# A change to a kernel

A Trainium2 kernel in raw Bass. Each change is traced through the code before it is run; then its result is given, and at the end why.

## The kernel

This version passes the check below. Parts that the changes do not touch are left out, as marked.

~~~python
import concourse.bass as bass
from concourse import mybir
from contextlib import ExitStack
import itertools
ALU = mybir.AluOpType
ACT = mybir.ActivationFunctionType
AX = mybir.AxisListType
F32 = mybir.dt.float32
F32R = mybir.dt.float32r
BF16 = mybir.dt.bfloat16
I32 = mybir.dt.int32
P = 128
TOK = 4096
D = 256
KD = D // P
TILE = 512
SUB = TILE // P
TILES = TOK // TILE
E = 16
TOP_K = 4
# ... lines 21 to 41 left out
HEADS = 16
HD = D // HEADS
SEQ = 1024
BATCH = TOK // SEQ
QT = SEQ // P
VW = 32
BIG = -1e30
QUAD = P // VW
QUADS = HEADS // QUAD
SPLIT = 3
# ... lines 52 to 66 left out
def load_rows_y(pool, u, y_sb, y_used, y_loaded, y_dram):
# ... lines 68 to 70 left out
    rows = y_dram[u * P * TOP_K:(u + 1) * P * TOP_K, :].rearrange("(p k) d -> p k d", k=TOP_K)
    pool.dma_start(y_sb[:, r, :, :], rows).then_inc(y_loaded[r], 16)
def add_pair(dve, u, xs, y_sb, y_loaded, cw_at, add_step, y_used):
# ... lines 74 to 76 left out
    for k in range(TOP_K):
        for s in range(2):
# ... lines 79 to 81 left out
            last = dve.scalar_tensor_tensor(out=row, in0=y_sb[:, (u + s) % ring, k, :], scalar=cw_at[:, u + s, k:k + 1], in1=row,
                                            op0=ALU.mult, op1=ALU.add)
            last.then_inc(add_step if k < TOP_K - 1 else y_used, 1)
def project_phase(nc, name, before, x_in, w_qkv, b_qkv, q_dram, k_dram, v_sb, stack0, first_loaded, consts, combine=None, lookup=None):
# ... lines 86 to 92 stand in the diff
        def sb(n, shape, dt=F32):
            return ctx.enter_context(nc.sbuf_tensor(f"{name}_{n}", shape, dt))
        def ps(n, shape, dt=F32):
            return ctx.enter_context(nc.psum_tensor(f"{name}_{n}", shape, dt))
        used = PhaseSemaphores(nc)
        def sem(n):
            return used.new(f"{name}_{n}")
# ... lines 100 to 108 left out
        rstd = sb("rstd", [P, 2, SUB])
        shift = sb("shift", [P, 2, SUB])
# ... lines 111 to 117 stand in the diff
            bv_parts = sb("bv_parts", [1, 2, D], F32R)
            ones = sb("ones", [1, P], F32R)
            bv_hi_ready = sem("bv_hi_ready")
# ... lines 121 to 127 stand in the diff
        w_hi_ready = sem("w_hi_ready")
        w_ready = sem("w_ready")
        ones_ready = sem("ones_ready")
# ... lines 131 to 142 left out
        rest_ready = sem("rest_ready")
        second_ready = sem("second_ready")
        parts_ready = sem("parts_ready")
        qk_stored = [sem("qk_stored0"), sem("qk_stored1")]
        v_full = sem("v_full")
        v_ready = sem("v_ready")
        if combine:
# ... lines 150 to 152 left out
            y_used = sem("y_used")
            add_step = sem("add_step")
# ... lines 155 to 161 stand in the diff
            TAIL = INTER - (CHUNKS - 1) * P
            WIDE = CHUNKS * 3 * D
# ... lines 164 to 184 stand in the diff
            found_ready = sem("found_ready")
            found_stored = [sem("found_stored0"), sem("found_stored1")]
        x_in_v = x_in.rearrange("(t s p) d -> t p s d", p=P, s=SUB)
        v_v = v_sb[:, :].rearrange("p (b h k w) -> p b h k w", b=BATCH, h=HEADS, k=QT)
        def x_complete(engine, t):
            engine.wait_ge(x_loaded[t % RX], 16 * (t // RX + 1))
# ... lines 191 to 197 stand in the diff
            return w[:, n, :, :].rearrange("p k (m d h) -> p (k m) d h", d=HD, h=HEADS // KD) if n < 2 else w[:, n, :, :]
        def by_dim(w, n):
            return w[:, n, :, :].rearrange("p k (m h d) -> p (k m) d h", d=HD, h=HEADS // KD) if n < 2 else w[:, n, :, :]
        with nc.Block() as block:
            @block.sync
            def _(sp):
# ... lines 204 to 209 left out
                def load_idx(c):
                    slot = idx_int[:, idx_slot(c), :]
# ... lines 212 to 219 stand in the diff
                        sp.dma_start(slot[:, 2 * D:3 * D], idx[2][c * P:(c + 1) * P, :]).then_inc(loaded, 16)
                    else:
                        sp.wait_ge(idx_padded, 1)
                        for m in range(2):
# ... lines 224 to 235 stand in the diff
                for t in range(1, RX):
                    load_x(t)
                if biased:
                    for n in range(2):
                        for m in range(KD):
                            some = b_qkv[n][m * P:(m + 1) * P].rearrange("(h d) -> d h", d=HD)
                            sp.dma_start(b_col[:, 2 * n + m:2 * n + m + 1], some, allow_slow_non_contiguous=True).then_inc(b_loaded, 16)
# ... lines 243 to 250 stand in the diff
                        x_complete(sp, t)
                        sp.dma_start(x_out_v[t, :, :, :], x_sb[:, t % RX, :, :]).then_inc(x_stored[t % RX], 16)
                    if lookup:
# ... lines 254 to 258 left out
                    for m in range(4):
                        dram = (q_dram, k_dram)[m // 2]
                        sp.wait_ge(parts_ready, t * 4 + m + 1)
                        sp.dma_start(dram[t // 2, m % KD, :, :, (t % 2) * TILE:(t % 2 + 1) * TILE].rearrange("l r t -> r l t"),
# ... lines 263 to 268 stand in the diff
                    for r in range(2):
                        sp.wait_ge(found_stored[r], 16 * len(range(r, PIECES, 2)))
# ... lines 271 to 276 left out
            def _(pool):
                def rstd_of(n):
# ... lines 279 to 285 left out
                    pool.wait_ge(rstd_ready, n + 1)
                    pool.wait_ge(minus_ready, n + 1)
# ... lines 288 to 306 stand in the diff
                    for n, (a, b) in enumerate(pairs):
                        last = pe.matmul(out, a, b, start=(n == 0), stop=(n == len(pairs) - 1))
                    return last
                def x_turn(n, kd):
                    use = KD * n + kd
                    pe.wait_ge(xn_ready, n + 1)
                    if use >= TB:
                        pe.wait_ge(t_free, use - TB + 1)
# ... lines 315 to 317 left out
                def project(t, m):
                    if t:
                        pe.wait_ge(rest_ready, (t - 1) * 4 + m + 1)
                    n, cols = m // 2, slice((m % 2) * P, (m % 2 + 1) * P)
                    pairs = []
                    for kd in range(KD):
                        pairs += [(w_hi[:, n, kd, cols], xT_hi[:, t % 2, kd, :]), (w_hi[:, n, kd, cols], xT_lo[:, t % 2, kd, :]),
# ... lines 325 to 332 stand in the diff
                        for kd in range(KD):
                            pairs += [(xT_hi[:, t % 2, kd, toks], w_hi[:, 2, kd, :]), (xT_hi[:, t % 2, kd, toks], w_lo[:, 2, kd, :]),
# ... lines 335 to 365 stand in the diff
                for t in range(TILES):
                    pe.wait_ge(t_free, KD * t + KD)
# ... lines 368 to 383 left out
            def _(act):
                def copy_part(out, m, ps_):
                    if biased:
                        return act.activation(out, ps_, ACT.Identity, bias=b_col[:, m:m + 1])
                    return act.activation(out, ps_, ACT.Copy)
                def first(t, m):
                    act.wait_ge(qk_full, 4 * t + m + 1)
                    if t >= 2:
                        act.wait_ge(qk_stored[t % 2], 64 * (t // 2))
# ... lines 393 to 404 stand in the diff
                    if n >= 2:
# ... lines 406 to 410 left out
                def x_hi(n, kd):
# ... lines 412 to 473 stand in the diff
                    dve.wait_ge(x_loaded[t % RX], 16 * (t // RX + 1))
                    add_pair(dve, t * SUB + 2 * pair, x_sb[:, t % RX, 2 * pair:2 * pair + 2, :], y_sb, y_loaded, cw_at, add_step, y_used)
                def find_moments(n):
# ... lines 477 to 487 left out
                    dve.tensor_scalar(minus[:, :], moments[:, :, 0], -1.0, None, ALU.mult).then_inc(minus_ready, 1)
                def x_lo(n, kd):
                    dve.wait_ge(xh_ready, KD * n + kd + 1)
                    dve.tensor_tensor(xT_lo[:, n % 2, kd, :], t_ps[:, (KD * n + kd) % TB, :], xT_hi[:, n % 2, kd, :].bitcast(F32),
# ... lines 492 to 523 stand in the diff
                        dve.wait_ge(lut_step, 2 * l - 1)
                        dve.tensor_tensor(lut_rest[:, l - 1, :], lut_rest[:, l - 2, :] if l > 1 else lut_row[:, :], lut_part[:, l - 1, :],
                                          ALU.subtract).then_inc(lut_step, 1)
# ... lines 527 to 596 stand in the diff
TURN_AFTER = 2
STEPS = [(half, j) for half in range(2) for j in range((half + 1) * SUB)]
def step_queries(half, j):
    first = max(half * TILE, j * P)
# ... lines 601 to 606 left out
    last = [0] * banks
# ... lines 608 to 631 left out
def load_stack(sp, n, q_dram, k_dram, q_to, k_to, loaded):
    b, quad = divmod(n, QUADS)
    q_v, k_v = (x[b, quad // 2, :, :, :].rearrange("l (d q h) t -> (l d) q (h t)", d=HD, h=QUAD)[:, quad % 2, :] for x in (q_dram, k_dram))
    for at, ql, kl, count in STACK:
        to = slice(at * HD, (at + count) * HD)
        sp.dma_start(q_to[to, :, :], q_v[ql * HD:(ql + count) * HD, :]).then_inc(loaded, 16)
        sp.dma_start(k_to[to, :, :], k_v[kl * HD:(kl + count) * HD, :]).then_inc(loaded, 16)
def heads_phase(nc, name, before, q_dram, k_dram, v_sb, stack0, first_loaded, o_dram, inv_dram, x_in, x_out, w_o, b_o, consts):
    ident, identb = consts["ident"], consts["identb"]
    R = 3
    NQ = BATCH * QUADS
    UNITS = QUAD * QT
    PIECES = QUAD * len(STEPS)
# ... lines 645 to 647 left out
    DEPTH = 6 * HD
    ROWS = DEPTH + SPLIT
# ... lines 650 to 654 left out
    biased = b_o is not None
# ... lines 656 to 669 left out
    with ExitStack() as ctx:
        def sb(n, shape, dt=F32):
            return ctx.enter_context(nc.sbuf_tensor(f"{name}_{n}", shape, dt))
        def ps(n, shape, dt=F32):
            return ctx.enter_context(nc.psum_tensor(f"{name}_{n}", shape, dt))
        used = PhaseSemaphores(nc)
        def sem(n):
            return used.new(f"{name}_{n}")
# ... lines 678 to 705 left out
        ones_ready = sem("ones_ready")
# ... lines 707 to 711 left out
        parts_ready = sem("parts_ready")
# ... lines 713 to 730 left out
        own_ready = sem("own_ready")
# ... lines 732 to 898 left out
                def normalise(t, kd):
                    pool.wait_ge(rows_loaded[t % RS][kd], 16 * (t // RS + 1))
                    pool.wait_ge(inv_loaded[t % RB][kd], 16 * (t // RB + 1))
                    rows = rows_of(t)[:, kd, :]
                    pool.tensor_tensor(rows, rows, inv_all[:, t % RB, kd, :], ALU.mult).then_inc(early_ready, 1)
# ... lines 904 to 1064 left out
                def normalise(t, kd):
                    dve.wait_ge(rows_loaded[t % RS][kd], 16 * (t // RS + 1))
                    dve.wait_ge(inv_loaded[t % RB][kd], 16 * (t // RB + 1))
                    rows = rows_of(t)[:, kd, :]
                    dve.tensor_tensor(rows, rows, inv_all[:, t % RB, kd, :], ALU.mult).then_inc(late_ready, 1)
# ... lines 1070 to 1152 left out
    def sb(n, shape, dt=F32):
        return ctx.enter_context(nc.sbuf_tensor(n, shape, dt))
    ident = sb("ident", [P, P])
    identb = sb("identb", [P, P], BF16)
# ... lines 1157 to 1174 left out
    ident, eps, neg_half = consts["ident"], consts["eps"], consts["neg_half"]
# ... lines 1176 to 1189 left out
        def sb(n, shape, dt=F32):
            return ctx.enter_context(nc.sbuf_tensor(f"{name}_{n}", shape, dt))
        def ps(n, shape, dt=F32):
            return ctx.enter_context(nc.psum_tensor(f"{name}_{n}", shape, dt))
        used = PhaseSemaphores(nc)
        def sem(n):
            return used.new(f"{name}_{n}")
# ... lines 1197 to 1207 left out
        gate = sb("gate", [P, 2, TILE])
# ... lines 1209 to 1232 left out
        ones = sb("ones", [P, P], BF16)
# ... lines 1234 to 1385 left out
                def rstd_of(n):
                    pool.wait_ge(moments_done, n + 1)
                    pool.tensor_tensor(var_eps[:, :], moments[:, :, 1], eps[:, :], ALU.add).then_inc(var_done, 1)
                    pool.wait_ge(var_done, n + 1)
                    pool.tensor_tensor(rstd[:, :], var_eps[:, :], neg_half[:, :], ALU.pow).then_inc(rstd_ready, 1)
# ... lines 1391 to 1433 left out
                def chain(out, pairs, start, stop):
                    for n, (a, b) in enumerate(pairs):
                        last = pe.matmul(out, a, b, start=(start and n == 0), stop=(stop and n == len(pairs) - 1))
                    return last
# ... lines 1438 to 1531 left out
                def x_hi(n, kd):
                    act.wait_ge(t_full, TURN["x", n, kd] + 1)
                    act.activation(xT_hi[:, n % 2, kd, :], t_ps[:, :], ACT.Copy).then_inc(xh_ready, 1)
# ... lines 1535 to 1591 left out
                def x_lo(n, kd):
                    dve.wait_ge(xh_ready, KD * n + kd + 1)
                    dve.tensor_tensor(xT_lo[:, n % 2, kd, :], t_ps[:, :], xT_hi[:, n % 2, kd, :].bitcast(F32), ALU.subtract)\
                       .then_inc(t_free, 1)
# ... lines 1596 to 1794 left out
    ident = consts["ident"]
# ... lines 1796 to 1799 left out
    RI = 2 * AHEAD
    PE_ENGINE, SP_ENGINE, ACT_ENGINE = mybir.EngineType.PE, mybir.EngineType.SP, mybir.EngineType.Activation
    with ExitStack() as ctx:
        def sb(n, shape, dt=F32):
            return ctx.enter_context(nc.sbuf_tensor(f"{name}_{n}", shape, dt))
        def ps(n, shape, dt=F32):
            return ctx.enter_context(nc.psum_tensor(f"{name}_{n}", shape, dt))
        used = PhaseSemaphores(nc)
        def sem(n):
            return used.new(f"{name}_{n}")
# ... lines 1810 to 1812 left out
        gate = sb("gate", [P, 2, P])
# ... lines 1814 to 1913 left out
                def x_hi(s):
                    act.wait_ge(x_full, s + 1)
                    if s >= RH:
                        act.wait_ge(gu_full, s - RH + 1)
                    act.activation(xT_hi[:, s % RH, :, :].rearrange("p k t -> p (k t)"), xT_ps[:, s % 2, 0:D], ACT.Copy).then_inc(xh_ready, 1)
# ... lines 1919 to 1950 left out
                def x_lo(s):
                    dve.wait_ge(xh_ready, s + 1)
                    dve.tensor_tensor(xT_lo[:, s % RH, :, :].rearrange("p k t -> p (k t)"), xT_ps[:, s % 2, 0:D],
                                      xT_hi[:, s % RH, :, :].rearrange("p k t -> p (k t)").bitcast(F32), ALU.subtract).then_inc(xl_ready, 1)
# ... lines 1955 to 1985 left out
def lut_phase(nc, name, before, x_in, x_out, w_dram, inter, consts, combine=None):
    ident, eps, neg_half = consts["ident"], consts["eps"], consts["neg_half"]
    NC = -(-inter // P)
    FULL = NC - 1
    HALF = P // 2
# ... lines 1991 to 1997 left out
    with ExitStack() as ctx:
        def sb(n, shape, dt=F32):
            return ctx.enter_context(nc.sbuf_tensor(f"{name}_{n}", shape, dt))
        def ps(n, shape, dt=F32):
            return ctx.enter_context(nc.psum_tensor(f"{name}_{n}", shape, dt))
        used = PhaseSemaphores(nc)
        def sem(n):
            return used.new(f"{name}_{n}")
# ... lines 2006 to 2018 left out
        gate = sb("gate", [P, 2, TILE])
# ... lines 2020 to 2061 left out
        with nc.Block() as block:
# ... lines 2063 to 2096 left out
                def gather(u):
                    load_rows_y(pool, u, y_sb, y_used, y_loaded, y_dram)
# ... lines 2099 to 2108 left out
                def chain(out, pairs, start, stop):
                    for n, (a, b) in enumerate(pairs):
                        last = pe.matmul(out, a, b, start=(start and n == 0), stop=(stop and n == len(pairs) - 1))
                    return last
# ... lines 2113 to 2176 left out
            def _(act):
# ... lines 2178 to 2185 left out
                def x_hi(n, kd):
                    act.wait_ge(t_full, TURN["x", n, kd] + 1)
                    act.activation(xT_hi[:, n % 2, kd, :], t_ps[:, :], ACT.Copy).then_inc(xh_ready, 1)
# ... lines 2189 to 2204 left out
                def split_hi(c):
                    act.wait_ge(raw_loaded[c], 16)
                    act.activation(w_hi[:, c, :], w_raw[:, c, :], ACT.Copy).then_inc(w_hi_ready, 1)
# ... lines 2208 to 2229 left out
            def _(dve):
                def combine_rows(t, pair):
                    dve.wait_ge(x_loaded[t % RX], 16 * (t // RX + 1))
                    add_pair(dve, t * SUB + 2 * pair, x_sb[:, t % RX, 2 * pair:2 * pair + 2, :], y_sb, y_loaded, cw_at, add_step, y_used)
                def find_moments(n):
# ... lines 2235 to 2247 left out
                    dve.tensor_scalar(minus[:, :], moments[:, :, 0], -1.0, None, ALU.mult).then_inc(minus_ready, 1)
                def x_lo(n, kd):
                    dve.wait_ge(xh_ready, KD * n + kd + 1)
                    dve.tensor_tensor(xT_lo[:, n % 2, kd, :], t_ps[:, :], xT_hi[:, n % 2, kd, :].bitcast(F32), ALU.subtract)\
                       .then_inc(t_free, 1)
                def product(g):
# ... lines 2254 to 2260 left out
                    up = u_ps[:, g % 2, :] if c < FULL else g_ps[lower, g % 2, :]
                    dve.scalar_tensor_tensor(out=hid[rows, g % 2, :], in0=gate[rows, g % 2, :], scalar=GAIN, in1=up,
                                             op0=ALU.mult, op1=ALU.mult).then_inc(hid_ready, 1)
                def hidden_lo(g):
                    rows = rows_of(g % NC)
# ... lines 2266 to 2277 left out
                def split_lo(c):
                    dve.wait_ge(w_hi_ready, c + 1)
                    dve.tensor_tensor(w_lo[:, c, :], w_raw[:, c, :], w_hi[:, c, :].bitcast(F32), ALU.subtract).then_inc(w_ready, 1)
# ... lines 2281 to 2313 left out
def attention_phase(nc, name, before, x_in, x_out, q_dram, k_dram, o_dram, inv_dram, w_qkv, b_qkv, w_o, b_o, consts, combine=None, lookup=None):
    with ExitStack() as ctx:
        v_sb = ctx.enter_context(nc.sbuf_tensor(f"{name}_v_sb", [P, BATCH * HEADS * QT * VW], F32))
# ... lines 2317 to 2322 left out
def macaron(nc, t, out):
    def dram(name, shape, dt=F32):
        return nc.dram_tensor(name, shape, dt, kind="Internal").ap()
    INTER = t["L1_ffn_gate_idx"].shape[1]
    CHUNKS = -(-INTER // P)
    x1, x2, x4, x5 = (dram(f"x{n}", [TOK, D]) for n in (1, 2, 4, 5))
    x_mid = dram("x_mid", [TOK, D])
    q_dram = dram("q_dram", [BATCH, KD, SPLIT, P, SEQ], BF16)
    k_dram = dram("k_dram", [BATCH, KD, SPLIT, P, SEQ], BF16)
# ... lines 2332 to 2343 stand in the diff
        rows_at = ctx.enter_context(nc.sbuf_tensor("rows_at", [P, TILES * SUB, TOP_K], I32))
        cw_at = ctx.enter_context(nc.sbuf_tensor("cw_at", [P, TILES * SUB, TOP_K], F32))
        consts = make_constants(nc, ctx)
        before = PhaseSemaphores(nc)
# ... lines 2348 to 2373 left out
    for entry in _INS:
# ... lines 2375 to 2387 left out
~~~

## The check

Each version is built for the chip and then run in the instruction-level simulator with its race detector on. The run must end, and the outputs must be finite and agree with the reference within bounds. A version can fail by a data race, a semaphore race, a deadlock, NaN or inf, wrong values, a read of memory that it has not written, or a refusal by the build. The simulator fills memory that was never written with NaN and refuses most reads of bytes that still belong to an earlier tile.

## Change 1, to the kernel above

~~~diff
--- before.py
+++ after.py
@@ -86,7 +86,8 @@
     ident, eps, neg_half, identb = consts["ident"], consts["eps"], consts["neg_half"], consts["identb"]
     biased = b_qkv is not None
     RX = 3
-    TB = 1 if lookup else 2
+    TB, VB = (1, 1) if lookup else (2, 2)
+    RR = 4 if lookup else 2
     FIRST_STACK = TILES - 1 if combine else 4
     NQ = 4 * TILES
     with ExitStack() as ctx:
@@ -111,7 +112,7 @@
         xT_hi = sb("xT_hi", [P, 2, KD, TILE], F32R)
         xT_lo = sb("xT_lo", [P, 2, KD, TILE], F32R)
         parts = sb("parts", [P, 2, 4, SPLIT, TILE], BF16)
-        rest = sb("rest", [P, 2, TILE])
+        rest = sb("rest", [P, RR, TILE])
         if biased:
             b_col = sb("b_col", [P, 4])
             bv_row = sb("bv_row", [1, D])
@@ -121,7 +122,7 @@
             bv_ready = sem("bv_ready")
         t_ps = ps("t_ps", [P, TB, TILE])
         qk_ps = ps("qk_ps", [P, 4, TILE])
-        v_ps = ps("v_ps", [P, 2, 2, D])
+        v_ps = ps("v_ps", [P, VB, 2, D])
         x_loaded = [sem(f"x_loaded{r}") for r in range(RX)]
         w_loaded = sem("w_loaded")
         b_loaded = sem("b_loaded")
@@ -155,7 +156,7 @@
             x_stored = [sem(f"x_stored{r}") for r in range(RX)]
             x_out_v = x_out.rearrange("(t s p) d -> t p s d", p=P, s=SUB)
         if lookup:
-            lut, idx, w_dram = lookup
+            lut, idx, w_dram, idx_dram = lookup
             LUT = lut.shape[0]
             INTER = idx[0].shape[1]
             CHUNKS = -(-INTER // P)
@@ -164,21 +165,41 @@
             PIECES = WIDE // TILE
             NM = 8
             HALF = P // 2
-            assert TAIL <= HALF and WIDE % TILE == 0
+            SETS = 4
+            ROWS = P // SETS
+            HIGH = LUT // SETS
+            FOUND = SPLIT * ROWS
+            UNITS = SETS * PIECES
+            RI, RC = 3, 2
+            assert TAIL <= HALF and WIDE % TILE == 0 and LUT % SETS == 0
             lut_row = sb("lut_row", [P, LUT])
             lut_part = sb("lut_part", [P, SPLIT, LUT], BF16)
             lut_rest = sb("lut_rest", [P, 2, LUT])
-            diag = sb("diag", [P, LUT, SPLIT, P], BF16)
-            idx_int = sb("idx_int", [P, 2, 3 * D], I32)
-            idx_b = sb("idx_b", [P, WIDE], BF16)
+            own_row = sb("own_row", [P, ROWS])
+            own_part = sb("own_part", [P, HIGH, SPLIT], BF16)
+            pick = sb("pick", [P, HIGH, SPLIT, ROWS], BF16)
+            join = sb("join", [P, SETS, P], BF16)
+            entry = sb("entry", [P, HIGH])
+            idx_int = sb("idx_int", [P, RI, 3 * D], I32)
+            idx_b = sb("idx_b", [P, 2, 3 * D], BF16)
+            copies = sb("copies", [P, RC, SETS, TILE], BF16)
+            picked = sb("picked", [P, 2, TILE], BF16)
             mask = sb("mask", [P, NM, TILE], BF16)
             found = sb("found", [P, 2, TILE])
             w_ps = ps("w_ps", [P, TILE])
+            p_ps = ps("p_ps", [P, TILE])
             lut_loaded = sem("lut_loaded")
             lut_step = sem("lut_step")
-            diag_ready = sem("diag_ready")
+            entry_ready = sem("entry_ready")
+            join_zeroed = sem("join_zeroed")
+            own_ready = sem("own_ready")
+            pick_ready = sem("pick_ready")
             idx_padded = sem("idx_padded")
-            idx_loaded = [sem(f"idx_loaded{r}") for r in range(2)]
+            idx_loaded = [sem(f"idx_loaded{r}") for r in range(RI)]
+            idx_stored = [sem(f"idx_stored{r}") for r in range(2)]
+            copies_loaded = [sem(f"copies_loaded{r}") for r in range(RC)]
+            picked_ready = sem("picked_ready")
+            joined = sem("joined")
             idx_ready = sem("idx_ready")
             mask_ready = sem("mask_ready")
             mask_used = sem("mask_used")
@@ -191,7 +212,7 @@
             if combine:
                 engine.wait_ge(y_used, SUB * (t + 1))
         def idx_slot(c):
-            return 1 if c == CHUNKS - 1 else 0
+            return RI - 1 if c == CHUNKS - 1 else c % (RI - 1)
         def part_at(l, m):
             return l if m < KD else SPLIT - 1 - l
         def in_order(w, n):
@@ -212,8 +233,8 @@
                     loaded = idx_loaded[idx_slot(c)]
                     gate_up = slot[:, 0:2 * D].rearrange("p (m k h) -> p m k h", m=2, k=KD)
                     if c < CHUNKS - 1:
-                        if c >= 1:
-                            sp.wait_ge(idx_ready, c)
+                        if c >= RI - 1:
+                            sp.wait_ge(idx_ready, c - RI + 2)
                         for m in range(2):
                             sp.dma_start(gate_up[:, m, :, :], idx[m].rearrange("(k p) h -> p k h", p=P)[:, :, c * P:(c + 1) * P])\
                                 .then_inc(loaded, 16)
@@ -224,12 +245,28 @@
                             sp.dma_start(gate_up[:, 0, :, m * HALF:m * HALF + TAIL],
                                          idx[m].rearrange("(k p) h -> p k h", p=P)[:, :, c * P:INTER]).then_inc(loaded, 16)
                         sp.dma_start(slot[HALF:HALF + TAIL, 2 * D:3 * D], idx[2][c * P:INTER, :]).then_inc(loaded, 16)
+                def store_idx(c):
+                    sp.wait_ge(idx_ready, c + 1)
+                    sp.dma_start(idx_dram[:, c * 3 * D:(c + 1) * 3 * D], idx_b[:, c % 2, :]).then_inc(idx_stored[c % 2], 16)
+                def load_copies(piece):
+                    if piece >= PIECES:
+                        return
+                    chunks = -(-(piece + 1) * TILE // (3 * D))
+                    for r in range(2):
+                        if len(range(r, chunks, 2)):
+                            sp.wait_ge(idx_stored[r], 16 * len(range(r, chunks, 2)))
+                    if piece >= RC:
+                        sp.wait_ge(mask_ready, LUT * (piece - RC + 1))
+                    rows = idx_dram[:, piece * TILE:(piece + 1) * TILE].rearrange("(q r) c -> r q c", r=ROWS)
+                    for b in range(SETS):
+                        sp.dma_start(copies[b * ROWS:(b + 1) * ROWS, piece % RC, :, :], rows).then_inc(copies_loaded[piece % RC], 16)
                 def store_found(piece):
                     sp.wait_ge(found_ready, piece + 1)
                     sp.dma_start(w_dram[:, piece * TILE:(piece + 1) * TILE], found[:, piece % 2, :]).then_inc(found_stored[piece % 2], 16)
                 if lookup:
                     sp.dma_start(lut_row[:, :], lut.rearrange("(a n) -> a n", a=1).to_broadcast([P, LUT])).then_inc(lut_loaded, 16)
                     load_idx(0)
+                    load_idx(1)
                 load_x(0)
                 for n, w in enumerate(w_qkv):
                     sp.dma_start(w_raw[:, n, :, :], w.rearrange("(k p) o -> p k o", p=P)).then_inc(w_loaded, 16)
@@ -243,8 +280,16 @@
                     sp.dma_start(bv_row[:, :], b_qkv[2].rearrange("(a d) -> a d", a=1)).then_inc(b_loaded, 16)
                 if lookup:
                     load_idx(CHUNKS - 1)
-                    for c in range(1, CHUNKS - 1):
+                    store_idx(0)
+                    load_copies(0)
+                    load_idx(2)
+                    store_idx(1)
+                    load_copies(1)
+                    for c in range(3, CHUNKS - 1):
                         load_idx(c)
+                        store_idx(c - 1)
+                    for c in range(CHUNKS - 2, CHUNKS):
+                        store_idx(c)
                 before.clear(sp)
                 for t in range(TILES):
                     if combine:
@@ -263,6 +308,8 @@
                                      parts[:, t % 2, m, :, :]).then_inc(qk_stored[t % 2], 16)
                         if m == 0 and t + RX < TILES:
                             load_x(t + RX)
+                        if lookup and m == 0:
+                            load_copies(t + 2)
                 if lookup:
                     for piece in range(TILES, PIECES):
                         store_found(piece)
@@ -288,19 +335,43 @@
                     pool.tensor_tensor(shift[:, b, :], minus[:, :], rstd[:, b, :], ALU.mult).then_inc(shift_ready, 1)
                 def gather(u):
                     load_rows_y(pool, u, y_sb, y_used, y_loaded, y_dram)
-                pads = v_sb[:, :].rearrange("p (n w) -> p n w", w=VW)
+                def third(t, m):
+                    pool.wait_ge(second_ready, 4 * t + m + 1)
+                    pool.tensor_tensor(parts[:, t % 2, m, part_at(2, m), :], rest[:, m % RR, :], parts[:, t % 2, m, part_at(1, m), :], ALU.subtract)\
+                        .then_inc(parts_ready, 1)
+                def make_pads():
+                    pads = v_sb[:, :].rearrange("p (n w) -> p n w", w=VW)
+                    pool.memset(pads[:, :, HD:VW], 0.0).then_inc(ones_ready, 1)
+                    pool.wait_ge(ones_ready, 1)
+                    pool.memset(pads[:, :, HD], 1.0).then_inc(ones_ready, 1)
+                    pool.wait_ge(ones_ready, 2)
                 if combine:
                     for u in range(SUB):
                         gather(u)
+                if lookup:
+                    pool.memset(join[:, :, :], 0.0).then_inc(join_zeroed, 1)
+                    rstd_of(0)
+                    for s in range(SUB):
+                        gather(SUB + s)
+                    for t in range(TILES):
+                        third(t, 0)
+                        if t + 1 < TILES:
+                            rstd_of(t + 1)
+                        third(t, 1)
+                        if t + 2 < TILES:
+                            for s in range(SUB):
+                                gather((t + 2) * SUB + s)
+                        third(t, 2)
+                        third(t, 3)
+                        if t == 2:
+                            make_pads()
+                    return
                 for t in range(TILES):
                     rstd_of(t)
                     if combine and t + 1 < TILES:
                         for s in range(SUB):
                             gather((t + 1) * SUB + s)
-                pool.memset(pads[:, :, HD:VW], 0.0).then_inc(ones_ready, 1)
-                pool.wait_ge(ones_ready, 1)
-                pool.memset(pads[:, :, HD], 1.0).then_inc(ones_ready, 1)
-                pool.wait_ge(ones_ready, 2)
+                make_pads()
             @block.tensor
             def _(pe):
                 def chain(out, pairs):
@@ -325,8 +396,9 @@
                                   (w_lo[:, n, kd, cols], xT_hi[:, t % 2, kd, :])]
                     chain(qk_ps[:, m, :], pairs).then_inc(qk_full, 1)
                 def values(t, half):
-                    if t:
-                        pe.wait_ge(v_ready, (t - 1) * 2 + half + 1)
+                    use = 2 * t + half
+                    if use >= VB:
+                        pe.wait_ge(v_ready, use - VB + 1)
                     for s in range(2):
                         toks = slice((2 * half + s) * P, (2 * half + s + 1) * P)
                         pairs = []
@@ -335,31 +407,37 @@
                                       (xT_lo[:, t % 2, kd, toks], w_hi[:, 2, kd, :])]
                         if biased:
                             pairs += [(ones[:, :], bv_parts[:, 0, :]), (ones[:, :], bv_parts[:, 1, :])]
-                        last = chain(v_ps[:, half, s, :], pairs)
+                        last = chain(v_ps[:, half % VB, s, :], pairs)
                     last.then_inc(v_full, 1)
-                def look_up(piece, quarter):
-                    for k in range(quarter * LUT // 4, (quarter + 1) * LUT // 4):
-                        n = piece * LUT + k
-                        if k == 0 and piece:
-                            pe.wait_ge(found_ready, piece)
-                        pe.wait_ge(mask_ready, n + 1)
-                        for l in range(SPLIT):
-                            last = pe.matmul(w_ps[:, :], diag[:, k, l, :], mask[:, n % NM, :],
-                                             start=(k == 0 and l == 0), stop=(k == LUT - 1 and l == SPLIT - 1))
-                        last.then_inc(mask_used, 1)
+                def join_up(u):
+                    piece, q = divmod(u, SETS)
+                    pe.wait_ge(picked_ready, u + 1)
+                    if q == 0 and piece:
+                        pe.wait_ge(found_ready, piece)
+                    pe.matmul(w_ps[:, :], join[0:FOUND, q, :], picked[0:FOUND, u % 2, :], start=(q == 0), stop=(q == SETS - 1))\
+                      .then_inc(joined, 1)
+                def look_up(u):
+                    if u:
+                        join_up(u - 1)
+                    if u < UNITS:
+                        for a in range(HIGH):
+                            n = u * HIGH + a
+                            pe.wait_ge(mask_ready, n + 1)
+                            pe.matmul(p_ps[0:FOUND, :], pick[:, a, :, :].rearrange("p l r -> p (l r)"), mask[:, n % NM, :],
+                                      start=(a == 0), stop=(a == HIGH - 1)).then_inc(mask_used, 1)
                 def some_lookup(t, quarter):
-                    if lookup and t + 2 < PIECES:
-                        look_up(t + 2, quarter)
+                    if lookup and (t + 2) * SETS + quarter <= UNITS:
+                        look_up((t + 2) * SETS + quarter)
                 if lookup:
-                    pe.wait_ge(diag_ready, LUT // 4)
-                    for quarter in range(4):
-                        look_up(0, quarter)
-                    for quarter in range(3):
-                        look_up(1, quarter)
+                    pe.wait_ge(pick_ready, 2)
+                    for u in range(SETS + 2):
+                        look_up(u)
                 x_turn(0, 0)
                 if lookup:
-                    look_up(1, 3)
+                    look_up(SETS + 2)
                 x_turn(0, 1)
+                if lookup:
+                    look_up(SETS + 3)
                 pe.wait_ge(w_ready, 3)
                 if biased:
                     pe.wait_ge(bv_ready, 1)
@@ -393,12 +471,12 @@
                     copy_part(parts[:, t % 2, m, part_at(0, m), :], m, qk_ps[:, m, :]).then_inc(first_ready, 1)
                 def second(t, m):
                     act.wait_ge(rest_ready, 4 * t + m + 1)
-                    act.activation(parts[:, t % 2, m, part_at(1, m), :], rest[:, m % 2, :], ACT.Copy).then_inc(second_ready, 1)
+                    act.activation(parts[:, t % 2, m, part_at(1, m), :], rest[:, m % RR, :], ACT.Copy).then_inc(second_ready, 1)
                 def copy_values(t, half):
                     act.wait_ge(v_full, t * 2 + half + 1)
                     for s in range(2):
                         last = act.activation(v_v[:, t // 2, :, (t % 2) * SUB + 2 * half + s, 0:HD],
-                                              v_ps[:, half, s, :].rearrange("p (h d) -> p h d", h=HEADS), ACT.Copy)
+                                              v_ps[:, half % VB, s, :].rearrange("p (h d) -> p h d", h=HEADS), ACT.Copy)
                     last.then_inc(v_ready, 1)
                 def normalise(n):
                     act.wait_ge(shift_ready, n + 1)
@@ -412,62 +490,90 @@
                     act.wait_ge(t_full, KD * n + kd + 1)
                     act.activation(xT_hi[:, n % 2, kd, :], t_ps[:, (KD * n + kd) % TB, :], ACT.Copy).then_inc(xh_ready, 1)
                 def read_idx(c):
-                    act.wait_ge(idx_loaded[idx_slot(c)], 48 if c == CHUNKS - 1 else 48 * (c + 1))
-                    act.activation(idx_b[:, c * 3 * D:(c + 1) * 3 * D], idx_int[:, idx_slot(c), :], ACT.Copy).then_inc(idx_ready, 1)
+                    act.wait_ge(idx_loaded[idx_slot(c)], 48 if c == CHUNKS - 1 else 48 * (c // (RI - 1) + 1))
+                    if c >= 2:
+                        act.wait_ge(idx_stored[c % 2], 16 * (c // 2))
+                    act.activation(idx_b[:, c % 2, :], idx_int[:, idx_slot(c), :], ACT.Copy).then_inc(idx_ready, 1)
+                def copy_picked(u):
+                    if u and u % SETS == 0:
+                        copy_found(u // SETS - 1)
+                    if u < UNITS:
+                        act.wait_ge(mask_used, HIGH * (u + 1))
+                        if u >= 2:
+                            act.wait_ge(joined, u - 1)
+                        act.activation(picked[0:FOUND, u % 2, :], p_ps[0:FOUND, :], ACT.Copy).then_inc(picked_ready, 1)
+                def some_picked(t, quarter):
+                    if lookup and (t + 2) * SETS + quarter <= UNITS:
+                        copy_picked((t + 2) * SETS + quarter)
                 def copy_found(piece):
-                    act.wait_ge(mask_used, (piece + 1) * LUT)
+                    act.wait_ge(joined, (piece + 1) * SETS)
                     if piece >= 2:
                         act.wait_ge(found_stored[piece % 2], 16 * (piece // 2))
                     act.activation(found[:, piece % 2, :], w_ps[:, :], ACT.Copy).then_inc(found_ready, 1)
                 if lookup:
                     read_idx(0)
+                    read_idx(1)
                 for n in range(3):
                     act.wait_ge(w_loaded, 48)
                     act.activation(in_order(w_hi, n), by_dim(w_raw, n), ACT.Copy).then_inc(w_hi_ready, 1)
-                if lookup:
-                    read_idx(1)
                 if biased:
                     act.wait_ge(b_loaded, 80)
                     act.activation(bv_parts[:, 0, :], bv_row[:, :], ACT.Copy).then_inc(bv_hi_ready, 1)
                 if lookup:
-                    copy_found(0)
-                    read_idx(2)
+                    for c in range(2, CHUNKS):
+                        read_idx(c)
+                    for u in range(SETS):
+                        copy_picked(u)
                 normalise(0)
+                if lookup:
+                    for u in range(SETS, SETS + 2):
+                        copy_picked(u)
                 x_hi(0, 0)
+                if lookup:
+                    copy_picked(SETS + 2)
                 x_hi(0, 1)
                 if lookup:
-                    copy_found(1)
-                    for c in range(3, CHUNKS):
-                        read_idx(c)
+                    copy_picked(SETS + 3)
                 if not combine:
                     normalise(1)
                 for t in range(TILES):
-                    if combine and t + 1 < TILES:
-                        normalise(t + 1)
+                    if combine:
+                        first(t, 0)
+                        first(t, 1)
+                        second(t, 0)
+                        first(t, 2)
+                        copy_values(t, 0)
+                        first(t, 3)
+                        copy_values(t, 1)
+                        second(t, 1)
+                        if t + 1 < TILES:
+                            normalise(t + 1)
+                        some_picked(t, 0)
+                        second(t, 2)
+                        some_picked(t, 1)
+                        second(t, 3)
+                        if t + 1 < TILES:
+                            x_hi(t + 1, 0)
+                            some_picked(t, 2)
+                            x_hi(t + 1, 1)
+                            some_picked(t, 3)
+                        continue
                     first(t, 0)
                     first(t, 1)
                     second(t, 0)
-                    if not combine and t + 1 < TILES:
+                    if t + 1 < TILES:
                         x_hi(t + 1, 0)
                     first(t, 2)
                     second(t, 1)
-                    if not combine and t + 1 < TILES:
+                    if t + 1 < TILES:
                         x_hi(t + 1, 1)
                     first(t, 3)
-                    if combine and t + 1 < TILES:
-                        x_hi(t + 1, 0)
                     second(t, 2)
                     second(t, 3)
                     for half in range(2):
                         copy_values(t, half)
-                        if not combine and half == 0 and t + 2 < TILES:
+                        if half == 0 and t + 2 < TILES:
                             normalise(t + 2)
-                    if not combine:
-                        continue
-                    if t + 1 < TILES:
-                        x_hi(t + 1, 1)
-                    if lookup and t + 2 < PIECES:
-                        copy_found(t + 2)
             @block.vector
             def _(dve):
                 def combine_rows(t, pair):
@@ -492,32 +598,43 @@
                                       ALU.subtract).then_inc(t_free, 1)
                 def take_first(t, m):
                     dve.wait_ge(first_ready, 4 * t + m + 1)
-                    if 4 * t + m >= 2:
-                        dve.wait_ge(parts_ready, 4 * t + m - 1)
+                    if 4 * t + m >= RR:
+                        dve.wait_ge(parts_ready, 4 * t + m - RR + 1)
                     one = parts[:, t % 2, m, part_at(0, m), :]
                     if biased:
-                        dve.scalar_tensor_tensor(out=rest[:, m % 2, :], in0=qk_ps[:, m, :], scalar=b_col[:, m:m + 1], in1=one,
+                        dve.scalar_tensor_tensor(out=rest[:, m % RR, :], in0=qk_ps[:, m, :], scalar=b_col[:, m:m + 1], in1=one,
                                                  op0=ALU.add, op1=ALU.subtract).then_inc(rest_ready, 1)
                     else:
-                        dve.tensor_tensor(rest[:, m % 2, :], qk_ps[:, m, :], one, ALU.subtract).then_inc(rest_ready, 1)
+                        dve.tensor_tensor(rest[:, m % RR, :], qk_ps[:, m, :], one, ALU.subtract).then_inc(rest_ready, 1)
                 def third(t, m):
                     dve.wait_ge(second_ready, 4 * t + m + 1)
-                    dve.tensor_tensor(parts[:, t % 2, m, part_at(2, m), :], rest[:, m % 2, :], parts[:, t % 2, m, part_at(1, m), :], ALU.subtract)\
+                    dve.tensor_tensor(parts[:, t % 2, m, part_at(2, m), :], rest[:, m % RR, :], parts[:, t % 2, m, part_at(1, m), :], ALU.subtract)\
                        .then_inc(parts_ready, 1)
-                def masks(piece, quarter):
-                    for k in range(quarter * LUT // 4, (quarter + 1) * LUT // 4):
-                        n = piece * LUT + k
-                        if k == 0:
-                            dve.wait_ge(idx_ready, -(-(piece + 1) * TILE // (3 * D)))
+                def masks(u):
+                    piece, q = divmod(u, SETS)
+                    if q == 0:
+                        dve.wait_ge(copies_loaded[piece % RC], 16 * SETS * (piece // RC + 1))
+                    for a in range(HIGH):
+                        n = u * HIGH + a
                         if n >= NM:
                             dve.wait_ge(mask_used, n - NM + 1)
-                        dve.tensor_scalar(mask[:, n % NM, :], idx_b[:, piece * TILE:(piece + 1) * TILE], float(k), None, ALU.is_equal)\
+                        dve.tensor_scalar(mask[:, n % NM, :], copies[:, piece % RC, q, :], entry[:, a:a + 1], None, ALU.is_equal)\
                            .then_inc(mask_ready, 1)
                 def some_masks(t, quarter):
                     if lookup and t + 2 < PIECES:
-                        masks(t + 2, quarter)
-                if lookup:
-                    dve.memset(idx_int[:, 1, :], -1).then_inc(idx_padded, 1)
+                        masks((t + 2) * SETS + quarter)
+                def make_picks():
+                    dve.memset(idx_int[:, RI - 1, :], -1).then_inc(idx_padded, 1)
+                    for b in range(SETS):
+                        for a in range(HIGH):
+                            last = dve.memset(entry[b * ROWS:(b + 1) * ROWS, a:a + 1], float(SETS * a + b))
+                    last.then_inc(entry_ready, 1)
+                    dve.tensor_reduce(own_row[:, :], ident[:, :].rearrange("p (b r) -> p r b", r=ROWS), AX.X, ALU.max).then_inc(own_ready, 1)
+                    dve.wait_ge(own_ready, 1)
+                    dve.wait_ge(join_zeroed, 1)
+                    for q in range(SETS):
+                        last = dve.tensor_copy(join[:, q, q * ROWS:(q + 1) * ROWS], own_row[:, :])
+                    last.then_inc(pick_ready, 1)
                     dve.wait_ge(lut_loaded, 16)
                     dve.tensor_copy(lut_part[:, 0, :], lut_row[:, :]).then_inc(lut_step, 1)
                     for l in range(1, SPLIT):
@@ -527,70 +644,82 @@
                         dve.wait_ge(lut_step, 2 * l)
                         dve.tensor_copy(lut_part[:, l, :], lut_rest[:, l - 1, :]).then_inc(lut_step, 1)
                     dve.wait_ge(lut_step, 2 * SPLIT - 1)
-                    for k in range(0, LUT, 4):
-                        wide = [P, 4, SPLIT, P]
-                        dve.tensor_tensor(diag[:, k:k + 4, :, :], identb[:, :].unsqueeze(1).unsqueeze(1).to_broadcast(wide),
-                                          lut_part[:, :, k:k + 4].rearrange("p l k -> p k l").unsqueeze(3).to_broadcast(wide),
-                                          ALU.mult).then_inc(diag_ready, 1)
+                    for b in range(SETS):
+                        own = slice(b * ROWS, (b + 1) * ROWS)
+                        last = dve.tensor_copy(own_part[own, :, :], lut_part[own, :, :].rearrange("p l (a b) -> p a l b", b=SETS)[:, :, :, b])
+                    last.then_inc(lut_step, 1)
+                    dve.wait_ge(lut_step, 2 * SPLIT)
+                    wide = [P, HIGH * SPLIT, ROWS]
+                    dve.tensor_tensor(pick[:, :, :, :].rearrange("p a l r -> p (a l) r"), own_row[:, :].unsqueeze(1).to_broadcast(wide),
+                                      own_part[:, :, :].rearrange("p a l -> p (a l)").unsqueeze(2).to_broadcast(wide), ALU.mult).then_inc(pick_ready, 1)
+                    dve.wait_ge(entry_ready, 1)
+                def split_bias():
+                    dve.memset(ones[:, :].bitcast(F32), 1.0)
+                    dve.wait_ge(bv_hi_ready, 1)
+                    dve.tensor_tensor(bv_parts[:, 1, :], bv_row[:, :], bv_parts[:, 0, :].bitcast(F32), ALU.subtract)\
+                       .then_inc(bv_ready, 1)
+                if lookup:
+                    make_picks()
                 if not combine:
                     find_moments(0)
-                if lookup:
-                    masks(0, 0)
-                    masks(0, 1)
                 for n in range(3):
                     dve.wait_ge(w_hi_ready, n + 1)
                     dve.tensor_tensor(in_order(w_lo, n), by_dim(w_raw, n), in_order(w_hi, n).bitcast(F32), ALU.subtract)\
                         .then_inc(w_ready, 1)
+                if biased:
+                    split_bias()
                 if lookup:
-                    masks(0, 2)
-                    masks(0, 3)
+                    masks(0)
+                    masks(1)
                 if combine:
                     combine_rows(0, 0)
                 if lookup:
-                    masks(1, 0)
-                    masks(1, 1)
+                    masks(2)
+                    masks(3)
                 if combine:
                     combine_rows(0, 1)
                     find_moments(0)
                 if lookup:
-                    masks(1, 2)
-                    masks(1, 3)
-                if biased:
-                    dve.memset(ones[:, :].bitcast(F32), 1.0)
-                    dve.wait_ge(bv_hi_ready, 1)
-                    dve.tensor_tensor(bv_parts[:, 1, :], bv_row[:, :], bv_parts[:, 0, :].bitcast(F32), ALU.subtract)\
-                       .then_inc(bv_ready, 1)
+                    for q in range(SETS):
+                        masks(SETS + q)
                 x_lo(0, 0)
                 x_lo(0, 1)
                 if not combine:
                     find_moments(1)
                 for t in range(TILES):
-                    if combine and t + 1 < TILES:
-                        combine_rows(t + 1, 0)
+                    if combine:
+                        if t + 1 < TILES:
+                            combine_rows(t + 1, 0)
+                        take_first(t, 0)
+                        if t + 1 < TILES:
+                            combine_rows(t + 1, 1)
+                            find_moments(t + 1)
+                        take_first(t, 1)
                         some_masks(t, 0)
+                        take_first(t, 2)
                         some_masks(t, 1)
-                        combine_rows(t + 1, 1)
-                        find_moments(t + 1)
+                        take_first(t, 3)
+                        some_masks(t, 2)
+                        if t + 1 < TILES:
+                            x_lo(t + 1, 0)
+                        some_masks(t, 3)
+                        if t + 1 < TILES:
+                            x_lo(t + 1, 1)
+                        continue
                     take_first(t, 0)
                     take_first(t, 1)
                     third(t, 0)
-                    if not combine and t + 1 < TILES:
+                    if t + 1 < TILES:
                         x_lo(t + 1, 0)
                     take_first(t, 2)
                     third(t, 1)
-                    if not combine and t + 1 < TILES:
+                    if t + 1 < TILES:
                         x_lo(t + 1, 1)
                     take_first(t, 3)
-                    some_masks(t, 2)
-                    some_masks(t, 3)
-                    if combine and t + 1 < TILES:
-                        x_lo(t + 1, 0)
                     third(t, 2)
-                    if not combine and t + 2 < TILES:
+                    if t + 2 < TILES:
                         find_moments(t + 2)
                     third(t, 3)
-                    if combine and t + 1 < TILES:
-                        x_lo(t + 1, 1)
         before.give_way(used)
 QUERY_ORDER = (5, 4, 1, 2, 7, 6, 0, 3)
 LEAD = 9
@@ -2332,12 +2461,13 @@
     o_dram = dram("o_dram", [BATCH, QUADS, P, SEQ])
     inv_dram = dram("inv_dram", [TILES, HEADS, TILE])
     w_dram = dram("w_dram", [P, CHUNKS * 3 * D])
+    idx_dram = dram("idx_dram", [P, CHUNKS * 3 * D], BF16)
     xs_dram = dram("xs_dram", [SPARE + E * P, DX])
     y_dram = dram("y_dram", [ROWS_Y + 2 * E * P, D])
     slot_dram = dram("slot_dram", [2, 256], I32)
     pad_dram = dram("pad_dram", [1, E], I32)
     moe = [t[f"L0_ffn_{w}"] for w in ("w_router", "we1", "we3", "we2", "ws1", "ws3", "ws2")]
-    lookup = (t["L1_ffn_lut"], [t[f"L1_ffn_{w}_idx"] for w in ("gate", "up", "down")], w_dram)
+    lookup = (t["L1_ffn_lut"], [t[f"L1_ffn_{w}_idx"] for w in ("gate", "up", "down")], w_dram, idx_dram)
     with ExitStack() as ctx:
         soft = [{n: [ctx.enter_context(nc.semaphore(f"moe{m}_{n}{r}")) for r in range(4)]
                  for n in ("scattered", "y_stored", "y_loaded")} for m in range(2)]
~~~

### Trace

1. Hunks in order.
- Setup: `VB`, `RR`; `rest` grows to `RR` slots, `v_ps` shrinks to `VB`.
- Lookup buffers: `diag` goes; `own_row`, `own_part`, `pick`, `join`, `entry`, `copies`, `picked`, PSUM `p_ps` and new semaphores arrive; `idx_b` becomes two slots, `idx_int` three.
- SP: `store_idx`, `load_copies`, new `load_idx` order.
- Pool: takes `third`, `join` zeroing, earlier gathers, `make_pads` at t=2.
- PE: `values` with `VB`; `look_up` per unit, with `join_up`.
- ACT: `read_idx`, `copy_picked`, new tile order.
- DVE: `make_picks`, `masks(u)`, new tile order, `split_bias` moved.
- `macaron`: `idx_dram`.

2. PSUM banks in lookup form: `t_ps` 1, `qk_ps` 4, `v_ps` [1,2,256] fp32 = 2 KiB = 1, `w_ps` 1, `p_ps` 1. Total 8, the limit in the Trainium skill's PSUM page. Without lookup: 2+4+2 = 8. This fits. SBUF: `diag` cost 768 bytes per LUT entry and is gone; `pick` costs 48 per entry. Additions are about 18 KiB against `diag` plus the old 2·WIDE bytes of `idx_b`. The total cannot be formed.

3. Does the new arithmetic find the same weight? Partition b*32+r of `copies` slot q holds index row q*32+r, by `"(q r) c -> r q c"`. `entry[p,a]` = 4a+b. `own_part` takes `lut_part[l, 4a+b]`, and `own_row[p,r]` is 1 when p%32 = r. So `p_ps[l*32+r]` sums one bf16 part, or zero for index -1; the bf16 `picked` copy is exact. `join[l*32+r, q, q*32+r]` = 1 adds the three parts into row q*32+r. The layout closes.

4. `make_picks`, DVE to DVE. `own_row` is read after `dve.wait_ge(own_ready, 1)`; `join` copies follow `join_zeroed`. `lut_step` counts 1, 2, 3, 4, 5, then the last `own_part` copy gives 6, waited as `2 * SPLIT`. `entry` is read after `entry_ready`. PE waits `pick_ready` 2, which covers `join` and `pick`. Start partitions 0, 32, 64, 96 and fp32 pointer scalars are legal.

5. Could `join_zeroed` hang? Pool issues gathers 0..3 first, while DVE waits before `combine_rows`. A gather would block only if the ring is under four; `y_loaded` is made for `r in range(4)` in `macaron`. With four slots the first four gathers reuse nothing, so the memset is reached.

6. Index path. `assert ... WIDE % TILE == 0` makes CHUNKS even; take 6, PIECES 9, UNITS 36 as an example (INTER is not printed). `load_idx(2)` waits `idx_ready` 1, `load_idx(3)` 2, `load_idx(4)` 3: each slot was read first. `read_idx(4)` waits `idx_loaded[0]` 48*3 = 144, three DMAs for each of chunks 0, 2, 4. Slot 2 gets 48 once, after `idx_padded`. `read_idx(2)` waits `idx_stored[0]` 16, `read_idx(5)` waits `idx_stored[1]` 32. SP issues store 2 after load 3 and store 3 after load 4, none needing later ACT work. No cycle.

7. Can different DMAs meet one `idx_stored` wait? Store 2 is issued after `read_idx(2)` waited store 0; store 4 after `read_idx(4)` waited 32. Only one increment per parity is in flight, so the DMA page's warning about shared semaphores is met.

8. `copies`: piece 0 needs one chunk, piece 1 two, piece 3 three, piece 8 six; `load_copies` waits those. Four DMAs give 64, matching `16 * SETS * (piece // RC + 1)`. Piece 2 overwrites slot 0 after `mask_ready` LUT, when all of piece 0's masks are complete. `idx_dram` is BF16 on both sides, so no cast goes through SP.

9. PE and ACT units. `look_up(u)` joins u-1 after `picked_ready` u, so ACT has read `p_ps` before it is restarted. `picked` slot u%2 is rewritten after `joined` u-1, the join of u-2. `copy_picked(4)` first runs `copy_found(0)`, waiting `joined` 4, which `look_up(4)` gives before its own matmuls. `join_up(4)` waits `found_ready` 1, already given. `join_up` starts `w_ps` only after that, so no read overlaps. Operands start at partition 0 with 96 rows, legal.

10. Preamble ring. PE runs units 0..5, `x_turn(0,0)`, unit 6, `x_turn(0,1)`, unit 7. With `TB` = 1 the second turn needs `x_lo(0,0)`, which DVE issues after mask unit 7. Unit 7's last mask waits `mask_used` 8*HIGH-8, while PE has given 7*HIGH. This holds for HIGH ≤ 8, that is LUT ≤ 32; at LUT 64 it would deadlock. LUT is `lut.shape[0]`, not printed. At 16, the requirement is 24 against 28.

11. Tile t. Pool `third(t,0)` follows ACT `second(t,0)`, which needs `take_first(t,0)`. `rstd_of(t+1)` needs `find_moments(t+1)`, placed before DVE's first mask of the tile. Gathers for t+2 need `combine_rows(t+1)`, also earlier. SP's `load_copies(t+2)` needs `parts_ready` 4t+1 and piece t's masks; DVE's masks of piece t+2 follow. Masks lag lookups by eight, two units at HIGH 4. No cycle among printed engines.

12. `rest` slots: `take_first` waits `parts_ready` 4t+m-3, the third of the same m one tile back. Pool touches only SBUF there, so the PSUM ban on GpSimd is respected. `xT_hi` slot reuse follows `first(t, ...)`, after PE left tile t-1.

13. `v_ps` with one slot: `values(t,1)` waits `v_ready` 2t+1, so ACT must copy half 0 first; it does, before `first(t,3)`. `normalise(t+1)` now follows both copies, so PE must issue both values before `x_turn(t+1,0)`. PE's tile body is left out, as is whether `some_lookup(7,0)` is reached for the last join. `some_picked(7,0)` waits `joined` 36 there. No printed line shows either violated.

14. `make_pads` writes HD:VW of each head; ACT writes 0:HD. They are disjoint. `split_bias` waits `bv_hi_ready`, which ACT gives without any mask. It closes.

15. No fault follows from the printed lines. The riskiest new access is the restart of `p_ps`, closed by `pe.wait_ge(picked_ready, u + 1)`. The remaining doubt is a deadlock from the unseen PE order or a large LUT. The forecast is a pass.

Verdict before the run: it passes the check (chance of passing: 74 in 100).

### Result

The version passed the check. It also gave the right result on a Trainium2 chip.

## Why change 1 passed

A near version failed with a semaphore race:

~~~text
SemaphoreRace: Activation (I-17596) waits for semaphore $243 attn0_proj_idx_stored >= 64, which can be met by SP (I-16212) (incremented it to 64) and also by SP (I-16214) (incremented it to 80): on hardware the wait may pass after either.
~~~

From that version to this one:

~~~diff
--- before.py
+++ after.py
@@ -197,5 +197,5 @@
             idx_padded = sem("idx_padded")
             idx_loaded = [sem(f"idx_loaded{r}") for r in range(RI)]
-            idx_stored = sem("idx_stored")
+            idx_stored = [sem(f"idx_stored{r}") for r in range(2)]
             copies_loaded = [sem(f"copies_loaded{r}") for r in range(RC)]
             picked_ready = sem("picked_ready")
@@ -248,9 +248,12 @@
                 def store_idx(c):
                     sp.wait_ge(idx_ready, c + 1)
-                    sp.dma_start(idx_dram[:, c * 3 * D:(c + 1) * 3 * D], idx_b[:, c % 2, :]).then_inc(idx_stored, 16)
+                    sp.dma_start(idx_dram[:, c * 3 * D:(c + 1) * 3 * D], idx_b[:, c % 2, :]).then_inc(idx_stored[c % 2], 16)
                 def load_copies(piece):
                     if piece >= PIECES:
                         return
-                    sp.wait_ge(idx_stored, 16 * -(-(piece + 1) * TILE // (3 * D)))
+                    chunks = -(-(piece + 1) * TILE // (3 * D))
+                    for r in range(2):
+                        if len(range(r, chunks, 2)):
+                            sp.wait_ge(idx_stored[r], 16 * len(range(r, chunks, 2)))
                     if piece >= RC:
                         sp.wait_ge(mask_ready, LUT * (piece - RC + 1))
@@ -490,5 +493,5 @@
                     act.wait_ge(idx_loaded[idx_slot(c)], 48 if c == CHUNKS - 1 else 48 * (c // (RI - 1) + 1))
                     if c >= 2:
-                        act.wait_ge(idx_stored, 16 * (c - 1))
+                        act.wait_ge(idx_stored[c % 2], 16 * (c // 2))
                     act.activation(idx_b[:, c % 2, :], idx_int[:, idx_slot(c), :], ACT.Copy).then_inc(idx_ready, 1)
                 def copy_picked(u):
~~~

The change could most easily have broken in the two-slot `idx_b` ring, where ACT must not refill a slot that SP's store still reads.

In the near version one `idx_stored` counted all stores. `act.wait_ge(idx_stored, 16 * (c - 1))` asks 64 at c = 5, meaning stores 0 to 3. Store 4 waits only for `idx_ready` 5, which `read_idx(4)` gives, so it can be in flight beside store 3. The message's increments to 64 and 80 are, likely, those two. The DMA page of the Trainium skill states the rule: DMAs in flight together need separate semaphores where a wait counts only the earlier one, since a later one's early increments can fill the count.

The passing version has `.then_inc(idx_stored[c % 2], 16)` and `act.wait_ge(idx_stored[c % 2], 16 * (c // 2))`. `read_idx(5)` then asks 32 of slot 1, which only stores 1 and 3 can have raised. Store 5 needs `idx_ready` 6, which comes after that wait. `load_copies` likewise counts each parity.

The trace in hindsight. The forecast was right, and step 7 decided it: store c+2 is issued only after `read_idx(c + 2)` waited for store c.

Step 2's "Additions are about 18 KiB" is low. `rest` 4096, `own_row` 128, `join` 1024, `idx_int` 3072, `idx_b` 3072, `copies` 8192 and `picked` 2048 make 21,632 bytes before the LUT-sized tiles.

Step 11's "Masks lag lookups by eight" is reversed: `mask_used, n - NM + 1` lets masks run up to eight ahead.

Steps 5, 10, 11 and 13 rested partly on unprinted ring, `LUT` or PE order. The pass settles those deadlock doubts for the simulated inputs. Step 6's example of six chunks agrees with the near message, likely, since its ids leave no `load_idx` between the two stores.

To carry over. When a change adds DMA stores from a small ring, check for each wait whether a later store on the same semaphore can be issued before the awaited one has landed; one semaphore per slot closes it if refilling the slot waits for its store.
